# A change to a kernel

A Trainium2 kernel in raw Bass for eight cores. Each change is traced through the code before it is run; then its result is given, and at the end why.

## The inputs

From the reference program:

~~~python
kernel_name = 'mk_adaln_d1_jaxref_2048_7e5292'
~~~

The reference program's inputs, by name, type and shape, before any split over the cores:

~~~text
L0_attn_x: float32 [8, 2048, 2048]
L0_attn_Wq: float32 [2048, 2048]
L0_attn_Wk: float32 [2048, 512]
L0_attn_Wv: float32 [2048, 512]
L0_attn_Wo: float32 [2048, 2048]
L0_ffn_gate_w: float32 [2048, 6144]
L0_ffn_up_w: float32 [2048, 6144]
L0_ffn_down_w: float32 [6144, 2048]
L0_ffn_gate_scale: float32 [6144]
L0_ffn_up_scale: float32 [6144]
L0_ffn_down_scale: float32 [2048]
L0_c: float32 [8, 2048]
L0_wmod: float32 [2048, 12288]
~~~

## The kernel

This version passes the check below. Parts that the changes do not touch are left out, as marked.

~~~python
import math
from contextlib import ExitStack
import numpy as np
import concourse.bass as bass
import concourse.mybir as mybir
from concourse.bass_utils import run_bass_kernel_spmd
F32 = mybir.dt.float32
BF16 = mybir.dt.bfloat16
F8 = mybir.dt.float8e4
AF = mybir.ActivationFunctionType
ALU = mybir.AluOpType
AX = mybir.AxisListType
D = 2048
T = 2048
NK = 16
H, HK, HD = 16, 4, 128
I = 6144
NM = 48
EPS = 1e-5
QSCALE = 1.0 / math.sqrt(HD)
BIG = 1e30
SA, CA, GA_, SB, CB, GB_ = range(6)
_CACHE = {}
MODS = [(v, s) for s in range(4) for v in (SB, CB)]
MOD_STEP = [0, 1, 2, 3, 4, 5, 7, 8]
WB_SEQ = [["wv"] + [("m",) + MODS[i] for i in range(6)] + ["wq2"]
# ... lines 27 to 30 left out
    def put(tiles, first, slots):
        n = 16 * len(tiles)
        for i in range(n):
            sl = plan[first + i * slots // n]
            tile, kc = tiles[i // 16], i % 16
            if sl and sl[-1][0] == tile:
                sl[-1][2] = kc + 1
            else:
                sl.append([tile, kc, kc + 1])
# ... lines 40 to 48 left out
PLAN = attention_plan()
HEAD = ([("v", tc) for tc in range(8)]
# ... lines 51 to 53 left out
SA_BEHIND = {("k", 1, 1): 0, ("k", 1, 3): 1, ("v", 9): 2, ("v", 11): 3,
             ("k", 2, 1): 4, ("k", 2, 3): 5, ("v", 13): 6, ("v", 15): 7}
ROOTS = {("v", 1): (4,), ("v", 2): (5,), ("v", 3): (6, 7), ("k", 0, 0): (8,),
         ("k", 0, 1): (9,), ("k", 0, 2): (10,), ("k", 0, 3): (11,), ("v", 9): (12,), ("v", 10): (13,),
         ("v", 11): (14,), ("k", 2, 0): (15,)}
def dense_order():
    order = [("m", CA, s) for s in range(4)]
    for tile in HEAD:
        order.append(tile)
        if tile in SA_BEHIND:
            order.append(("sa", SA_BEHIND[tile]))
    order += [("b", 1), ("b", 0)] + [("q", 0, r) for r in range(4)]
    for sl in PLAN:
        order += [tile for tile, lo, hi in sl if hi == 16]
    order += [("wo", t) for t in range(4, 64)]
    return order
ORDER = dense_order()
IDX = {key: i for i, key in enumerate(ORDER)}
# ... lines 72 to 74 left out
STEPS = ["g1", "g5", "u1", "u5", "g6", "g2", "u6", "u2", "g7", "g3", "u7", "u3", "g4", "u4"]
NPAIR = 24
LN2_PAIRS = 8
GB_FIRST, GB_EACH = 1, 6
GB_ROW = [GB_FIRST + 3 * s + 2 for s in range(4)]
def gb_pair(h):
    return GB_FIRST + 3 * (h // 2) + (8 * (h % 2) + 7) // GB_EACH
def step_done(q, name):
    return 14 * q + STEPS.index(name) + 1
DN_LAG = [6 * tc // 8 for tc in range(8)]
NSL = 262
def pos(b):
    return (b + 2) % 4
def key_blocks(qc):
    return min(qc + 1, 5)
def build():
    nc = bass.Bass("TRN2", target_bir_lowering=False)
    stack = ExitStack()
    def dram(name, shape, dtype, kind):
        return nc.dram_tensor(name, shape, dtype, kind=kind).ap()
    xin = dram("x", [T, D], F32, "ExternalInput")
    wq = dram("wq", [4, 128, 16, 512], F32, "ExternalInput")
    wk = dram("wk", [1, 128, 16, 512], F32, "ExternalInput")
    wv = dram("wv", [1, 128, 16, 512], F32, "ExternalInput")
    wo = dram("wo", [4, 128, 16, 512], F32, "ExternalInput")
    wmod = dram("wmod", [20, 128, 16, 512], F32, "ExternalInput")
    wsa = dram("wsa", [8, 128, 16, 256], F32, "ExternalInput")
    gw = dram("gw", [NPAIR, 128, 4096], F32, "ExternalInput")
    uw = dram("uw", [NPAIR, 128, 4096], F32, "ExternalInput")
    dw = dram("dw", [4, 128, 48, 512], F32, "ExternalInput")
    c_p = dram("c_p", [128, 16], F32, "ExternalInput")
    gu_p = dram("gu_p", [128, 96], F32, "ExternalInput")
    ds_p = dram("ds_p", [1, D], F32, "ExternalInput")
    ident = dram("ident", [128, 128], F32, "ExternalInput")
    mask = dram("mask", [128, 2, 128], F32, "ExternalInput")
    yout = dram("y", [T, D], F32, "ExternalOutput")
    x1s = dram("x1s", [T, D], F32, "Internal")
    h2s = dram("h2s", [128, 2, 16, 512], BF16, "Internal")
    gbs = dram("gbs", [128, D], F32, "Internal")
    BASE, LIMIT = 16640, 229344
    def sb(name, shape, dtype, off):
        size = int(np.prod(shape[1:])) * mybir.dt.size(dtype)
        assert off % 32 == 0 and off + size <= LIMIT, (name, off, size)
        return nc.alloc_sbuf_tensor_at(name, shape, dtype, offset=off)
    O_S = BASE
    id_bf = sb("id_bf", [128, 128], BF16, O_S)
    s_mask = sb("s_mask", [128, 2, 128], BF16, O_S + 256)
    nmr = sb("nmr", [128, 32], F32, O_S + 768)
    cvec = sb("cvec", [128, 16], F32, O_S + 1536)
    csil = sb("csil", [128, 16], F32, O_S + 1600)
    gsus = sb("gsus", [128, 96], F32, O_S + 1664)
    modc = sb("modc", [128, 4, 16], F32, O_S + 2048)
    bn = sb("bn", [128, 2, 24], F32, O_S + 2304)
    mv = sb("mv", [128, 32, 2], F32, O_S + 2496)
    vare = sb("vare", [128, 32], F32, O_S + 2752)
    sd = sb("sd", [128, 32], F32, O_S + 2880)
    rstd = sb("rstd", [128, 32], F32, O_S + 3008)
    negmax = sb("negmax", [128, 2], F32, O_S + 3136)
    esum = sb("esum", [128, 2], F32, O_S + 3168)
    rsum = sb("rsum", [128, 2], F32, O_S + 3200)
    ones = sb("ones", [128, 128], F32, O_S + 3232)
    csilb = sb("csilb", [128, 16], BF16, O_S + 4288)
    sab = sb("sab", [128, 16], BF16, O_S + 4320)
    gac = sb("gac", [128, 3, 16], F32, O_S + 4352)
    bias = sb("bias", [128, 2, 4], F32, O_S + 4256)
    O_C = O_S + 4608
    gdi = sb("gdi", [128, 2, 4, 128], F32, O_C)
    wot = sb("wot", [128, 2, 512], F32, O_C)
    p5s = sb("p5s", [128, 2, 512], F32, O_C)
    yt = sb("yt", [128, 2, 512], F32, O_C)
    O_H = O_C + 4096
    h = sb("h", [128, 4, 16, 512], BF16, O_H)
    wos = sb("wos", [128, 4, 16, 512], BF16, O_H)
    fuse = sb("fuse", [128, NM, 1024], BF16, O_H)
    ds_b = sb("ds_b", [128, 4, 512], F32, O_H + 25 * 2048)
    gacc = sb("gacc", [128, 512], F32, O_H + 29 * 2048)
    gsg = sb("gsg", [128, 512], F32, O_H + 30 * 2048)
    grow = sb("grow", [128, 512], F32, O_H + 31 * 2048)
    O_A = O_H + 65536
    at = sb("at", [128, 4, 16, 512], BF16, O_A)
    O_K = O_A + 65536
    k_fm = [sb("k_fm%d" % g, [128, T], BF16, off) for g, off in
            enumerate((O_A + 45056, O_A + 61440, O_K + 4096, O_K + 12288))]
    v_two = [sb("v_two0", [128, 2, 8192], BF16, O_A + 12288),
             sb("v_two1", [128, 2, 4096], BF16, O_K)]
    ws = sb("ws", [128, 2, 8, 512], BF16, O_A + 16384)
    raw_at = (O_A + 40960, O_A + 57344, O_K + 8192)
    gu8 = [sb("gu8%d" % i, [128, 2, 16, 256], F8, off) for i, off in enumerate(raw_at)]
    ga_b = sb("ga_b", [128, D], F32, O_K)
    O_B = O_K + 16384
    wb = sb("wb", [128, 2, 16, 512], BF16, O_B)
    x1c = [sb("x1c%d" % i, [128, D], F32, off) for i, off in
           enumerate((O_B + 16384, O_B + 24576, O_K + 8192))]
    tw = [sb("tw%d" % i, [128, 8, 128], BF16,
             (O_B + 24576 if i < 4 else O_K) + i % 4 * 2048) for i in range(8)]
    gbr = sb("gbr", [128, 2, 512], F32, O_B + 24576 + 4096)
    O_Q = O_B + 32768
    q_fm = sb("q_fm", [128, 2, 4, 512], BF16, O_Q)
    s_p = sb("s_p", [128, 3, 640], BF16, O_Q + 8192)
    s_pt = sb("s_pt", [128, 2, 5, 4, 128], BF16, O_Q + 12032)
    h2st = sb("h2st", [128, 3, 512], BF16, O_Q + 16384)
    sy = sb("sy", [128, 4, 512], BF16, O_Q + 19456)
    yx = sb("yx", [128, 2, 512], F32, O_Q + 19456)
    h2b = [sb("h2b0", [128, 16, 512], BF16, O_B),
           sb("h2b1", [128, 16, 512], BF16, O_Q)]
    a11, a12 = h2b[0][:, 0:8, :], h2b[0][:, 8:16, :]
    a21, a22 = h2b[1][:, 0:8, :], h2b[1][:, 8:16, :]
    s1 = a21
    s2_b = sb("s2_b", [128, 8, 512], BF16, O_A + 49152)
    s3_b = sb("s3_b", [128, 8, 512], BF16, O_A + 32768)
    s4_b = sb("s4_b", [128, 8, 512], BF16, O_B + 16384)
    s2, s3, s4 = s2_b[:, :, :], s3_b[:, :, :], s4_b[:, :, :]
    wa = [sb("wa%d" % i, [128, 16, 512], BF16, off) for i, off in
          enumerate((O_Q, O_H + 16384, O_H + 32768, O_K))]
    sah = sb("sah", [128, 2, 16, 256], BF16, O_Q)
    xs = [sb("xs%d" % i, [128, D], F32, off) for i, off in
          enumerate((O_A + 4096, O_A + 20480, O_H + 49152, O_H + 57344))]
    wq0 = [sb("wq0%d" % i, [128, 8, 512], BF16, O_A + 16384 * i + 4096)
           for i in range(2)]
    xh_at = [O_A + 16384 * (2 + i // 3) + 4096 * (i % 3) for i in range(6)]
    xh_at += [O_A, O_A + 16384]
    xh1 = [sb("xh1%d" % i, [128, D], BF16, xh_at[i]) for i in range(8)]
    xh2 = [sb("xh2%d" % b, [128, 4, D], BF16, off) for b, off in
           enumerate((O_Q, O_A + 32768, O_A + 49152, O_A))]
    d8_at = [off + 4096 * i for off in raw_at for i in range(2)]
    d8_at += [O_K, O_K + 4096]
    d8 = [sb("d8%d" % i, [128, 8, 512], F8, off) for i, off in enumerate(d8_at)]
    PSf = nc.alloc_psum_tensor("PSf", [128, 4096], F32)
    def bank(i, w=512):
        return PSf[:, 512 * i:512 * i + w]
    def sem(name):
        return stack.enter_context(nc.semaphore(name))
    d_c = sem("d_c")
    d_k = sem("d_k")
    d_m = sem("d_m")
    d_x = [sem("d_x%d" % i) for i in range(4)]
    d_wa = [sem("d_wa%d" % i) for i in range(4)]
    d_sah = [sem("d_sah%d" % i) for i in range(2)]
    d_wq0 = sem("d_wq0")
    d_wb = [sem("d_wb%d" % i) for i in range(2)]
    d_wo = [sem("d_wo%d" % i) for i in range(4)]
    d_ws = [sem("d_ws%d" % i) for i in range(2)]
    d_gs = sem("d_gs")
    d_gb = [sem("d_gb%d" % i) for i in range(2)]
    d_xr = [sem("d_xr%d" % i) for i in range(3)]
    d_x1 = [sem("d_x1%d" % i) for i in range(3)]
    d_gu = [sem("d_gu%d" % i) for i in range(3)]
    d_d8 = [sem("d_d8%d" % i) for i in range(8)]
    d_ds = sem("d_ds")
    d_hs = [sem("d_hs%d" % i) for i in range(3)]
    d_h2 = [sem("d_h2%d" % i) for i in range(2)]
    d_yx = [sem("d_yx%d" % i) for i in range(2)]
    d_y = [sem("d_y%d" % i) for i in range(2)]
    c_sil = sem("c_sil")
    dv = sem("dv")
    c_bf = sem("c_bf")
    ln_var = sem("ln_var")
    ln_sd = sem("ln_sd")
    ln_rs = sem("ln_rs")
    ln_xh = sem("ln_xh")
    ln_mm = sem("ln_mm")
    ln_ea = sem("ln_ea")
    ln_ed = sem("ln_ed")
    l2_mm = sem("l2_mm")
    l2_ev = sem("l2_ev")
    sa_bf = sem("sa_bf")
    hs_d = sem("hs_d")
    kb_d = sem("kb_d")
    kb_p = sem("kb_p")
    dt_mm = sem("dt_mm")
    dt_fr = [sem("dt_fr%d" % i) for i in range(2)]
    at_qk = sem("at_qk")
    at_mx = sem("at_mx")
    at_ex = sem("at_ex")
    at_nm = sem("at_nm")
    at_tr = sem("at_tr")
    at_te = sem("at_te")
    at_av = sem("at_av")
    at_ae = sem("at_ae")
    wo_x1 = sem("wo_x1")
    ga_di = sem("ga_di")
    one_ok = sem("one_ok")
    gb_st = sem("gb_st")
    gb_rd = sem("gb_rd")
    sa_ok = sem("sa_ok")
    tw_ok = sem("tw_ok")
    wp_mm = sem("wp_mm")
    wx_a = sem("wx_a")
    wx_d = sem("wx_d")
    gu_si = sem("gu_si")
    gu_fu = sem("gu_fu")
    gb_mm = sem("gb_mm")
    gb_ok = sem("gb_ok")
    dn_pc = sem("dn_pc")
    dn_mm = sem("dn_mm")
    dn_ev = sem("dn_ev")
    dn_y = sem("dn_y")
    def slab(w, i):
        return w[i, :, :, :]
    def mod_slab(v, s):
        return wmod[4 * v + s - 4, :, :, :]
    def done(*tile):
        return IDX[tile] + 1
    def freed(e, *tile):
        t = IDX[tile]
        e.wait_ge(dt_fr[t % 2], t // 2 + 1)
    def landed(*what):
        key = what[0] if len(what) == 1 else what
        for slot in range(2):
            if key in WB_SEQ[slot]:
                return slot, 16 * (WB_SEQ[slot].index(key) + 1)
    def x1_landed(e):
        e.wait_ge(d_x1[0], 96)
        e.wait_ge(d_x1[1], 80)
        e.wait_ge(d_x1[2], 80)
    def sync_program(e):
        e.dma_start(cvec[:, :], c_p).then_inc(d_c, 16)
        e.dma_start(gsus[:, :], gu_p).then_inc(d_c, 16)
        for n in range(16):
            if n == 4:
                e.wait_ge(d_wb[0], 16)
            if n >= 4:
                e.wait_ge(ln_xh, n - 3)
            e.dma_start(xs[n % 4][:, :],
                        xin[n * 128:(n + 1) * 128, :]).then_inc(d_x[n % 4], 16)
        def load_x(tc):
            e.dma_start(x1c[tc % 3][:, :], xin[tc * 128:(tc + 1) * 128, :]
                        ).then_inc(d_xr[tc % 3], 16)
        def store_h2(i):
            e.wait_ge(l2_ev, i + 1)
            i -= 32
            e.dma_start(h2s[:, i // 16, i % 16, :],
                        h2st[:, i % 3, :]).then_inc(d_hs[i % 3], 16)
        e.wait_ge(dt_mm, done("q", 15, 3))
        load_x(0)
        load_x(1)
        e.wait_ge(at_av, 64)
        load_x(2)
        for w in range(64):
            tc = w // 4
            if w % 4 == 3:
                e.wait_ge(wo_x1, w + 1)
                e.dma_start(x1s[tc * 128:(tc + 1) * 128, :],
                            x1c[tc % 3][:, :]).then_inc(d_x1[tc % 3], 16)
                if 1 <= tc and tc + 2 < 16:
                    e.wait_ge(d_x1[(tc - 1) % 3], 16 * ((tc - 1) // 3 + 1))
                    e.wait_ge(ln_xh, 16 + tc)
                    load_x(tc + 2)
            if w in LN2_WO:
                for i in range(*LN2_WO[w]):
                    if i >= 32:
                        store_h2(i)
        e.wait_ge(dt_mm, done("wo", 63))
        for s in range(4):
            e.dma_start(ds_b[:, s, :], ds_p[:, s * 512:(s + 1) * 512]
                        .partition_broadcast(128)).then_inc(d_ds, 16)
        for p in range(NPAIR):
            if p < LN2_PAIRS:
                store_h2(48 + 2 * p)
                store_h2(49 + 2 * p)
            if p in GB_ROW:
                s = GB_ROW.index(p)
                e.wait_ge(gb_ok, s + 1)
                e.dma_start(gbs[:, s * 512:(s + 1) * 512], grow[:, :]
                            ).then_inc(d_gs, 16)
        e.wait_ge(d_hs[0], 16 * 11)
        e.wait_ge(d_hs[1], 16 * 11)
        e.wait_ge(d_hs[2], 16 * 10)
        x1_landed(e)
        e.wait_ge(d_gs, 64)
        for f in range(2):
            def load_yx(t):
                g = 32 * f + t
                s, tok = t // 8, f * 1024 + t % 8 * 128
                if g >= 2:
                    e.wait_ge(dn_y, g - 1)
                e.dma_start(yx[:, g % 2, :],
                            x1s[tok:tok + 128, s * 512:(s + 1) * 512]
                            ).then_inc(d_yx[g % 2], 16)
            def load_gbr(s):
                if s >= 2:
                    e.wait_ge(dn_ev, 32 * f + 8 * (s - 1))
                e.dma_start(gbr[:, s % 2, :], gbs[:, s * 512:(s + 1) * 512]
                            ).then_inc(d_gb[s % 2], 16)
            e.wait_ge(wp_mm, 14 * NPAIR * (f + 1))
            load_gbr(0)
            load_gbr(1)
            e.wait_ge(gu_fu, 4 * NPAIR * (f + 1))
            load_yx(0)
            load_yx(1)
            for t in range(32):
                g = 32 * f + t
                s, tok = t // 8, f * 1024 + t % 8 * 128
                e.wait_ge(dn_y, g + 1)
                e.dma_start(yout[tok:tok + 128, s * 512:(s + 1) * 512],
                            yt[:, g % 2, :]).then_inc(d_y[g % 2], 16)
                if t + 2 < 32:
                    load_yx(t + 2)
                if t in (7, 15):
                    load_gbr(t // 8 + 2)
                if f == 0 and t in (2, 4):
                    b = t // 2 - 1
                    e.dma_start(h2b[b][:, :, :], h2s[:, b, :, :]).then_inc(d_h2[b], 16)
        e.wait_ge(d_y[0], 512)
        e.wait_ge(d_y[1], 512)
    def gpsimd_program(e):
        e.dma_start(id_bf[:, :], ident).then_inc(d_k, 16)
        e.dma_start(s_mask[:, :, :], mask).then_inc(d_m, 16)
        def load_ca(s):
            e.dma_start(wa[s][:, :, :], mod_slab(CA, s)
                        ).then_inc(d_wa[s], 16)
        def load_sa(i):
            if i < 2:
                e.wait_ge(dt_mm, done("m", CA, 0))
            else:
                e.wait_ge(dt_mm, done("sa", i - 2))
            e.dma_start(sah[:, i % 2, :, :], slab(wsa, i)
                        ).then_inc(d_sah[i % 2], 16)
        def load_wb(slot, part):
            e.dma_start(wb[:, slot, :, :], part).then_inc(d_wb[slot], 16)
        def load_mod(v, s):
            load_wb(landed("m", v, s)[0], mod_slab(v, s))
        for s in range(4):
            load_ca(s)
        load_wb(0, slab(wv, 0))
        e.wait_ge(d_x[3], 32)
        load_wb(1, slab(wk, 0))
        for i in range(8):
            load_sa(i)
        e.wait_ge(ln_xh, 16)
        for i in range(2):
            e.dma_start(wq0[i][:, :, :], wq[0, :, 8 * i:8 * i + 8, :]
                        ).then_inc(d_wq0, 16)
        e.wait_ge(dt_mm, done("b", 1))
        load_wb(1, slab(wq, 1))
        e.wait_ge(dt_mm, done("b", 0))
        load_mod(*MODS[0])
        freed(e, "b", 1)
        for g in range(1, 4):
            e.tensor_scalar(k_fm[g][:, :], k_fm[g][:, :], bias[:, 1, g:g + 1], None,
                            ALU.add).then_inc(kb_p, 1)
        for i in range(1, 3):
            e.wait_ge(dt_mm, done("m", *MODS[i - 1]))
# ... lines 418 to 431 left out
        for s in range(4):
# ... lines 433 to 436 left out
            e.dma_start(wos[:, s, :, :], slab(wo, s)).then_inc(d_wo[s], 16)
        def load_gu(q):
            for i, w in enumerate((gw, uw)):
                e.dma_start(gu8[q % 3][:, i, :, :],
                            w[q % NPAIR, :, :].rearrange("p (c n) -> p c n", c=16)
                            ).then_inc(d_gu[q % 3], 16)
        def pair_read(q):
            e.wait_ge(wp_mm, 14 * (q + 1))
        def load_d8(n):
            f, s, pc = n // 24, n % 24 // 6, n % 6
            o = n - 8
            if n % 24 < 8:
                pair_read(24 * f + min(21 + n % 24 // 2, 23))
            if o >= 0:
                if o % 6 == 5:
                    e.wait_ge(dn_mm, 8 * (o // 6 + 1))
                else:
                    e.wait_ge(dn_pc, 5 * (o // 6) + o % 6 + 1)
            e.dma_start(d8[n % 8][:, :, :],
                        dw[s, :, 8 * pc:8 * pc + 8, :]).then_inc(
                            d_d8[n % 8], 16)
        def load_gb(h):
            if h >= 2:
                e.wait_ge(gb_st, 8 * (h - 1))
            s, k = h // 2, h % 2
            e.dma_start(ws[:, h % 2, :, :],
                        mod_slab(GB_, s)[:, 8 * k:8 * k + 8, :]).then_inc(d_ws[h % 2], 16)
        e.wait_ge(l2_mm, 32)
        load_gu(0)
        e.wait_ge(l2_mm, 48)
        load_gu(1)
        e.wait_ge(dt_mm, done("wo", 63))
        load_gb(0)
        load_gb(1)
        e.wait_ge(ln_xh, 31)
        e.wait_ge(d_x1[2], 80)
        load_gu(2)
        for p in range(3, NPAIR):
            for h in range(6):
                if gb_pair(h) + 3 == p:
                    load_gb(h + 2)
            pair_read(p - 3)
            load_gu(p)
        for n in range(24):
            load_d8(n)
        e.wait_ge(dn_mm, 24)
        load_gu(NPAIR)
        e.wait_ge(dn_mm, 28)
        load_gu(NPAIR + 1)
        e.wait_ge(dn_mm, 32)
        load_gu(NPAIR + 2)
        for p in range(3, NPAIR):
            pair_read(NPAIR + p - 3)
            load_gu(NPAIR + p)
        for n in range(24, 48):
            load_d8(n)
    def tensor_program(e):
        def four(dst, chunks, dc):
            for c in range(4):
                mm = e.transpose(dst.bitcast(BF16)[:, c * 128:(c + 1) * 128],
                                 chunks[c][:, dc * 128:(dc + 1) * 128], id_bf[:, :])
            return mm
        def ln1_tile(L):
            b, dc = LN1[L]
            if dc == 0:
                e.wait_ge(ln_xh, 4 * (b + 1))
            if L >= 4:
                e.wait_ge(ln_ea if L % 2 == 0 else ln_ed, L // 2 - 1)
            k = b % 2 * 4
            four(bank(L % 4), xh1[k:k + 4], dc).then_inc(ln_mm, 1)
        def ln2_tile(i, base):
            b, dc = i // 16, i % 16
            if dc == 0:
                e.wait_ge(ln_xh, 20 + 4 * b)
            if 4 <= i < 48:
                e.wait_ge(l2_ev, i - 3)
            four(bank(base), [xh2[b][:, c, :] for c in range(4)], dc
                 ).then_inc(l2_mm, 1)
        def columns(out, w, vec, n, lo=0, hi=16):
            for i in range(lo * n, hi * n):
                j, kc = i // 16, i % 16
                mm = e.matmul(out[:, j:j + 1], w[:, kc, j * 128:(j + 1) * 128],
                              vec[:, kc:kc + 1], start=(kc == 0), stop=(kc == 15))
            return mm
        def dense(tile, lo=0, hi=16):
            t = IDX[tile]
            out = bank(6 + t % 2)
            if lo == 0 and t >= 2:
                e.wait_ge(dt_fr[t % 2], t // 2)
            if tile[0] == "m" and tile[1] == CA:
                s = tile[2]
# ... lines 528 to 688 left out
        def fresh(b):
            e.matmul(bank(b), id_bf[:, :], a11[:, 0, :], start=True, stop=True,
                     skip_group_check=True)
        def product(b, w, act, begin, end):
            for kc in range(8):
                mm = e.matmul(bank(b), w[kc], act[:, kc, :], start=(begin and kc == 0),
                              stop=(end and kc == 7), skip_group_check=True)
            mm.then_inc(wp_mm, 1)
        def raw(q, i, k, n):
            return [gu8[q % 3][:, i, 8 * k + c, 128 * n:128 * (n + 1)] for c in range(8)]
        def summed(i):
            return [tw[i][:, c, :] for c in range(8)]
        def free_gate(q, n, b):
            if q == NPAIR:
                e.wait_ge(dn_ev, 25 + b)
            elif q > 0:
                e.wait_ge(gu_si, 4 * (q - 1) + n)
        def free_up(q, n, b):
            if q == NPAIR:
                e.wait_ge(dn_ev, 25 + b)
            elif q > 0:
                e.wait_ge(gu_fu, 4 * (q - 1) + n)
        def pair(q):
            f, p = q // NPAIR, q % NPAIR
# ... lines 713 to 765 left out
            if q < LN2_PAIRS:
                e.wait_ge(gu_fu, 4 * q + 1)
                ln2_tile(49 + 2 * q, 4)
            if f == 0 and p in GB_ROW:
# ... lines 770 to 783 left out
        for f in range(2):
            for p in range(NPAIR):
                pair(NPAIR * f + p)
            for rnd in range(24 + DN_LAG[7]):
                for tc in range(8):
                    n = rnd - DN_LAG[tc]
                    if n < 0 or n >= 24:
                        continue
# ... lines 792 to 795 left out
                    if tc == 0 and s == 0:
                        e.wait_ge(gu_fu, 4 * NPAIR * f + 16 * (pc + 1))
                    if n == 0 and tc < 4:
                        e.wait_ge(gu_si, 4 * NPAIR * (f + 1) - (3, 1, 0, 2)[tc])
                    elif n == 0:
                        e.wait_ge(gu_fu, 4 * NPAIR * (f + 1))
                    q = 8 * (4 * f + s) + tc
                    if pc == 0 and q >= 8:
                        e.wait_ge(dn_ev, q - 7)
                    for mi in range(8):
                        m = pc * 8 + mi
# ... lines 807 to 810 left out
                    if pc == 5:
                        mm.then_inc(dn_mm, 1)
                    elif tc == 7:
                        mm.then_inc(dn_pc, 1)
    def vector_program(e):
        own = [0]
        def mark(ins):
            own[0] += 1
            ins.then_inc(dv, 1)
        def settle():
            e.wait_ge(dv, own[0])
        def spread(n):
            settle()
            mark(e.bn_aggr(mv[:, n, :], bn[:, n % 2, :]))
            settle()
            e.tensor_scalar(vare[:, n:n + 1], mv[:, n, 1:2], EPS, None,
                            ALU.add).then_inc(ln_var, 1)
        def stats(n, tile):
            for i in range(4):
                mark(e.bn_stats(bn[:, n % 2, 6 * i:6 * i + 6],
                                tile[:, 512 * i:512 * (i + 1)]))
            spread(n)
        def inverse(n):
            e.wait_ge(ln_sd, n + 1)
            mark(e.reciprocal(rstd[:, n:n + 1], sd[:, n:n + 1]))
            settle()
        def ln1_chunk(n):
            e.wait_ge(d_x[n % 4], 16 * (n // 4 + 1))
            stats(n, xs[n % 4])
        def ln1_normal(n):
            inverse(n)
            if n in (8, 12):
                e.wait_ge(ln_mm, 16 if n == 8 else 32)
            e.tensor_scalar(xh1[n % 8][:, :], xs[n % 4][:, :], mv[:, n, 0:1],
                            rstd[:, n:n + 1], ALU.subtract,
                            ALU.mult).then_inc(ln_xh, 1)
        def ln1_evict(L):
            b, dc = LN1[L]
            e.wait_ge(ln_mm, L + 1)
            e.tensor_scalar(h[:, b, dc, :], bank(L % 4).bitcast(BF16)[:, 0:512],
                            modc[:, 1, dc:dc + 1], None, ALU.mult
                            ).then_inc(ln_ed, 1)
        def column_evict(tile, dst, plus=0.0):
            t = IDX[tile]
            e.wait_ge(dt_mm, t + 1)
            e.tensor_scalar(dst, bank(6 + t % 2, dst.shape[1]), plus, None,
                            ALU.add).then_inc(dt_fr[t % 2], 1)
        def mod_columns(v, s):
            dst = gac[:, 0, :] if v == GA_ else modc[:, {CA: 1, SB: 2, CB: 3}[v], :]
            column_evict(("m", v, s), dst[:, 4 * s:4 * s + 4],
                         1.0 if v in (CA, CB) else 0.0)
        e.memset(ones[:, :], 1.0).then_inc(one_ok, 1)
        e.wait_ge(c_sil, 1)
        e.wait_ge(d_c, 32)
        e.tensor_scalar(csilb[:, :], csil[:, :], 0.0, None, ALU.add).then_inc(c_bf, 1)
        def ln1_block(b):
            ln1_chunk(4 * b)
            for n in range(4 * b, 4 * b + 4):
                if n % 4 < 3:
                    ln1_chunk(n + 1)
                ln1_normal(n)
# ... lines 872 to 903 left out
        freed(e, "sa", 7)
        e.tensor_scalar(sab[:, :], modc[:, 0, :], 0.0, None, ALU.add).then_inc(sa_bf, 1)
        def shift(b, dc):
            e.tensor_scalar(h[:, b, dc, :], h[:, b, dc, :], modc[:, 0, dc:dc + 1],
                            None, ALU.add).then_inc(hs_d, 1)
        for b in range(3):
            for dc in range(16):
                shift(b, dc)
        def q_evict(j, r):
            t = IDX["q", j, r]
            e.wait_ge(dt_mm, t + 1)
            e.tensor_scalar(q_fm[:, j % 2, r, :], bank(6 + t % 2), -QSCALE, None,
                            ALU.mult).then_inc(dt_fr[t % 2], 1)
        def gate_row(dst, src, sg):
            settle()
            mark(e.tensor_scalar(sg, src, 0.0, 2.0, ALU.is_ge, ALU.mult))
            settle()
            return e.scalar_tensor_tensor(dst, sg, 1.0, src, ALU.subtract, ALU.mult)
        def ga_gate():
            x, sg, a = (gac[:, i, :] for i in range(3))
            for s in range(4):
                freed(e, "m", GA_, s)
            mark(gate_row(a, x, sg))
            settle()
            mark(e.tensor_scalar(a, a, 0.25, None, ALU.max))
            settle()
            mark(e.scalar_tensor_tensor(a, sg, 1.0, a, ALU.subtract, ALU.mult))
            settle()
        def ga_diagonals(q):
            if q >= 2:
                e.wait_ge(dt_mm, done("row", q - 2))
            for kc in range(4):
                ins = e.tensor_scalar(gdi[:, q % 2, kc, :], id_bf[:, :],
                                      gac[:, 2, 4 * q + kc:4 * q + kc + 1], None,
                                      ALU.mult)
            ins.then_inc(ga_di, 1)
        def ga_evict(q):
            t = IDX["row", q]
            e.wait_ge(dt_mm, t + 1)
            e.tensor_scalar(ga_b[:, q * 512:(q + 1) * 512], bank(6 + t % 2), 0.0, None,
                            ALU.add).then_inc(dt_fr[t % 2], 1)
        def wo_evict(w):
            tc, s = w // 4, w % 4
# ... lines 947 to 955 left out
            if s == 0:
                e.wait_ge(d_xr[tc % 3], 16 * (tc // 3 + 1))
            e.tensor_tensor(x1, wot[:, w % 2, :], x1, ALU.add).then_inc(wo_x1, 1)
            e.wait_ge(wo_x1, w + 1)
            mark(e.bn_stats(bn[:, tc % 2, 6 * s:6 * s + 6], x1))
            if s == 3:
                spread(16 + tc)
        def ln2_scale(n):
            inverse(n)
            e.tensor_scalar(nmr[:, n:n + 1], mv[:, n, 0:1], rstd[:, n:n + 1], -1.0,
                            ALU.mult, ALU.mult).then_inc(ln_rs, 1)
# ... lines 967 to 970 left out
        e.tensor_scalar(k_fm[0][:, :], k_fm[0][:, :], bias[:, 1, 0:1], None,
                        ALU.add).then_inc(kb_d, 1)
        for r in range(4):
            q_evict(0, r)
        for m in range(NSL):
# ... lines 976 to 997 left out
            if m >= 7 and (m - 7) % 4 == 0 and m - 7 < 256:
# ... lines 999 to 1001 left out
                e.tensor_scalar(
                    at[:, pos(qc // 4), 4 * g:4 * g + 4,
                       qc % 4 * 128:(qc % 4 + 1) * 128],
                    bank(5).rearrange("p (a b) -> p a b", a=4),
                    bias[:, 0, g:g + 1], None, ALU.add).then_inc(at_ae, 1)
            for tile, lo, hi in PLAN[m]:
                if hi < 16:
# ... lines 1009 to 1019 left out
        def s_three():
            e.tensor_tensor(s3, a11, a21, ALU.subtract).then_inc(sa_ok, 1)
        def s_one(f):
            e.wait_ge(sa_ok, 4 * f + 1)
            e.tensor_tensor(s1, a21, a22, ALU.add).then_inc(sa_ok, 1)
        def s_two(f):
            e.wait_ge(sa_ok, 4 * f + 2)
            e.tensor_tensor(s2, s1, a11, ALU.subtract).then_inc(sa_ok, 1)
        def s_four(f):
            e.wait_ge(sa_ok, 4 * f + 3)
            e.tensor_tensor(s4, a12, s2, ALU.subtract).then_inc(sa_ok, 1)
        def weight_sum(q, i):
            g = 8 * q + i
            r = gu8[q % 3]
            k = i % 2
            b11, b12 = r[:, k, 0:8, 0:128], r[:, k, 0:8, 128:256]
            b21, b22 = r[:, k, 8:16, 0:128], r[:, k, 8:16, 128:256]
            t = tw[i][:, :, :]
            if i < 2:
                e.wait_ge(d_gu[q % 3], 32 * (q // 3 + 1))
            if i in (2, 3, 6, 7):
                e.wait_ge(tw_ok, g - 1 if i < 4 else g - 3)
            if q > 0:
                e.wait_ge(wp_mm, step_done(q - 1, ("g5", "u5", "g6", "u6",
                                                   "g7", "u7", "g4", "u4")[i]))
            if i < 2:
                ins = e.tensor_tensor(t, b12, b11, ALU.subtract)
            elif i < 4:
                ins = e.tensor_tensor(t, b22, tw[i - 2][:, :, :], ALU.subtract)
            elif i < 6:
                ins = e.tensor_tensor(t, b22, b12, ALU.subtract)
            else:
                ins = e.tensor_tensor(t, b21, tw[i - 4][:, :, :], ALU.subtract)
            ins.then_inc(tw_ok, 1)
        def plus_p5(q, i):
            e.wait_ge(wx_a, 6 * q + 5 + i)
            e.tensor_tensor(bank(1 + 4 * i), bank(1 + 4 * i), p5s[:, i, :],
                            ALU.add).then_inc(wx_d, 1)
        def corner(q, i):
            e.wait_ge(wp_mm, step_done(q, ("g7", "u7")[i]))
            e.tensor_tensor(bank(3 + 4 * i), bank(2 + 4 * i), p5s[:, i, :],
                            ALU.add).then_inc(wx_d, 1)
        def fuse_tile(q, k, b, step, m, tt):
            m += 2 * (q % NPAIR)
            e.wait_ge(gu_si, 4 * q + k + 1)
            if step is None:
                e.wait_ge(wx_d, 4 * q + 4)
            else:
                e.wait_ge(wp_mm, step_done(q, step))
            e.scalar_tensor_tensor(
                fuse[:, m, tt * 512:(tt + 1) * 512], bank(b), gsus[:, 48 + m:49 + m],
                sy[:, k, :], ALU.mult, ALU.mult).then_inc(gu_fu, 1)
        def gb_steps(q, a, b):
            s, third = divmod(q - GB_FIRST, 3)
            for kc in range(GB_EACH * third + a, min(GB_EACH * third + b, 16)):
# ... lines 1075 to 1084 left out
                else:
                    e.wait_ge(gb_st, i)
                    ins = e.scalar_tensor_tensor(gacc[:, :], src, csil[:, kc:kc + 1],
                                                 gacc[:, :], ALU.mult, ALU.add)
                ins.then_inc(gb_st, 1)
        def gb_row(s):
# ... lines 1091 to 1094 left out
                e.wait_ge(d_gs, 16 * s)
            settle()
            mark(e.tensor_scalar(sg, bank(3), 0.0, 2.0, ALU.is_ge, ALU.mult))
            settle()
            e.scalar_tensor_tensor(dst, sg, 1.0, bank(3), ALU.subtract,
                                   ALU.mult).then_inc(gb_rd, 1)
            e.wait_ge(gb_rd, s + 1)
            mark(e.scalar_tensor_tensor(dst, dst, 0.25, ds_b[:, s, :],
                                        ALU.max, ALU.mult))
            settle()
            e.scalar_tensor_tensor(dst, sg, 1.0, dst, ALU.subtract,
                                   ALU.mult).then_inc(gb_ok, 1)
        for w in range(4, 64):
            wo_evict(w)
            if w % 4 == 0:
                ln2_scale(15 + w // 4)
            if w == 45:
                e.wait_ge(l2_ev, 32)
                e.wait_ge(l2_mm, 32)
                s_three()
            if w == 47:
                s_one(0)
            if w == 58:
                e.wait_ge(ln_xh, 30)
                e.wait_ge(d_x1[1], 80)
            if 58 <= w < 62:
                weight_sum(0, w - 58)
            if w == 62:
                e.wait_ge(l2_mm, 48)
                s_two(0)
        ln2_scale(31)
        for i in (4, 5, 6, 7):
            weight_sum(0, i)
        for f in range(2):
            if f == 1:
                for i in range(2, 7):
                    weight_sum(NPAIR, i)
            for p in range(NPAIR):
                q = NPAIR * f + p
                if q == 15:
                    e.wait_ge(d_gs, 64)
                if q == 16:
                    e.wait_ge(l2_mm, 64)
                more = p + 1 < NPAIR
                if q > 0:
                    weight_sum(q, 7)
                if f == 0:
                    gb_steps(q, 0, 1)
                if more:
                    weight_sum(q + 1, 0)
                if f == 0:
                    gb_steps(q, 1, 3)
                if more:
                    weight_sum(q + 1, 1)
                if q == 0:
                    e.wait_ge(ln_xh, 32)
                    e.wait_ge(d_x1[0], 96)
                    s_four(0)
                if more:
                    weight_sum(q + 1, 2)
                plus_p5(q, 0)
                if f == 0:
                    gb_steps(q, 3, 4)
                if more:
                    weight_sum(q + 1, 3)
                plus_p5(q, 1)
                fuse_tile(q, 0, 4, "u2", 0, 0)
                corner(q, 0)
                if more:
                    weight_sum(q + 1, 4)
                if f == 0:
                    gb_steps(q, 4, 6)
                corner(q, 1)
                if f == 0 and p in GB_ROW:
                    gb_row(GB_ROW.index(p))
                fuse_tile(q, 1, 7, None, 1, 1)
                if more:
                    weight_sum(q + 1, 5)
                fuse_tile(q, 2, 5, "u3", 1, 0)
                if more:
                    weight_sum(q + 1, 6)
                fuse_tile(q, 3, 6, "u4", 0, 1)
            for t in range(32):
                g = 32 * f + t
                s = t // 8
                e.wait_ge(dn_mm, g + 1)
                if g >= 2:
                    e.wait_ge(d_y[g % 2], 16 * (g // 2))
                if t % 8 == 0:
                    e.wait_ge(d_gb[s % 2], 32 * f + 16 * (s // 2 + 1))
                e.tensor_tensor(yt[:, g % 2, :], bank(t % 8), gbr[:, s % 2, :],
                                ALU.mult).then_inc(dn_ev, 1)
                e.wait_ge(dn_ev, g + 1)
                e.wait_ge(d_yx[g % 2], 16 * (g // 2 + 1))
                e.tensor_tensor(yt[:, g % 2, :], yt[:, g % 2, :], yx[:, g % 2, :],
                                ALU.add).then_inc(dn_y, 1)
                if f == 0 and t in (16, 17, 18, 19):
                    if t == 16:
                        e.wait_ge(d_h2[0], 16)
                        e.wait_ge(d_h2[1], 16)
                        s_three()
                    elif t == 17:
                        s_one(1)
                    elif t == 18:
                        s_two(1)
                    else:
                        s_four(1)
                if f == 0 and t == 29:
                    weight_sum(NPAIR, 0)
                    weight_sum(NPAIR, 1)
    def scalar_program(e):
        def root(n):
            e.wait_ge(ln_var, n + 1)
            e.sqrt(sd[:, n:n + 1], vare[:, n:n + 1]).then_inc(ln_sd, 1)
        def ln1_evict(L):
            b, dc = LN1[L]
            e.wait_ge(ln_mm, L + 1)
            e.activation(h[:, b, dc, :], bank(L % 4).bitcast(BF16)[:, 0:512],
                         AF.Identity, bias=0.0,
                         scale=modc[:, 1, dc:dc + 1]).then_inc(ln_ea, 1)
        def ln2_normal(n):
            e.wait_ge(ln_rs, n - 15)
            e.activation(xh2[n // 4 - 4][:, n % 4, :], x1c[(n - 16) % 3][:, :],
                         AF.Identity, bias=nmr[:, n:n + 1],
                         scale=rstd[:, n:n + 1]).then_inc(ln_xh, 1)
        def ln2_evict(i, base):
            b, dc = i // 16, i % 16
            e.wait_ge(l2_mm, i + 1)
            if b < 2:
                dst = h2b[b][:, dc, :]
            else:
# ... lines 1226 to 1232 left out
        def v_evict(tc):
            t = IDX["v", tc]
            e.wait_ge(dt_mm, t + 1)
            for i in range(2):
                ins = e.copy(v_two[i][:, :, tc * 128:(tc + 1) * 128],
                             bank(6 + t % 2)[:, i * 256:(i + 1) * 256]
                             .rearrange("p (a b) -> p a b", a=2))
            ins.then_inc(dt_fr[t % 2], 1)
        def k_evict(tt, kh):
            t = IDX["k", tt, kh]
            e.wait_ge(dt_mm, t + 1)
            e.copy(k_fm[kh][:, tt * 512:(tt + 1) * 512],
                   bank(6 + t % 2)).then_inc(dt_fr[t % 2], 1)
# ... lines 1246 to 1276 left out
                e.copy(s_pt[:, quad % 2, 0:nb, it % 4, :],
                       bank(4).bitcast(BF16)[:, 0:128 * nb].rearrange(
                           "p (a b) -> p a b", a=nb)).then_inc(at_te, 1)
            if m < 256:
                w = 128 * key_blocks(m // 4 % 16)
                e.wait_ge(at_mx, m + 1)
                if m >= 3:
                    e.wait_ge(at_tr, m - 2)
                e.activation(s_p[:, m % 3, 0:w],
                             PSf[:, m % 2 * 1024:m % 2 * 1024 + w],
                             AF.Exp, bias=negmax[:, m % 2:m % 2 + 1],
                             scale=-1.0,
                             accum_out=esum[:, m % 2:m % 2 + 1]).then_inc(at_ex, 1)
        e.wait_ge(at_av, 64)
        for w in range(3, 64):
            if w % 4 == 3:
                root(16 + w // 4)
            if w % 4 == 1 and w >= 5:
                ln2_normal(15 + w // 4)
            if w in LN2_WO:
                for i in range(*LN2_WO[w]):
                    ln2_evict(i, i % 4)
        ln2_normal(31)
        def spare(q, i):
            e.wait_ge(wp_mm, step_done(q, ("g1", "u1")[i]))
            if q == NPAIR:
                e.wait_ge(dn_ev, (26, 30)[i])
            elif q > 0:
                e.wait_ge((gu_si, gu_fu)[i], 4 * (q - 1) + 3)
            e.copy(bank(1 + 4 * i), bank(4 * i)).then_inc(wx_a, 1)
        def keep_p5(q, i):
            e.wait_ge(wp_mm, step_done(q, ("g5", "u5")[i]))
            if q == 0:
                e.wait_ge(wo_x1, 64)
            elif q == NPAIR:
                e.wait_ge(d_y[0], 256)
                e.wait_ge(d_y[1], 256)
            else:
                e.wait_ge(wx_d, 4 * (q - 1) + 3 + i)
            e.copy(p5s[:, i, :], bank(3 + 4 * i)).then_inc(wx_a, 1)
        def spare_six(q, i):
            e.wait_ge(wp_mm, step_done(q, ("g6", "u6")[i]))
            if q == NPAIR:
                e.wait_ge(dn_ev, (27, 31)[i])
            elif q > 0:
                e.wait_ge((gu_si, gu_fu)[i], 4 * q)
            e.copy(bank(2 + 4 * i), bank(1 + 4 * i)).then_inc(wx_a, 1)
        def gate_tile(q, k, b, step, m):
            m += 2 * (q % NPAIR)
            if step is None:
                e.wait_ge(wx_d, 4 * q + 3)
            else:
                e.wait_ge(wp_mm, step_done(q, step))
            if q == NPAIR and k == 0:
                e.wait_ge(dn_y, 32)
            elif q > 0:
                e.wait_ge(gu_fu, 4 * (q - 1) + k + 1)
            e.activation(sy[:, k, :], bank(b), AF.Silu, bias=0.0,
                         scale=gsus[:, m:m + 1]).then_inc(gu_si, 1)
        for q in range(2 * NPAIR):
            spare(q, 0)
            keep_p5(q, 0)
            spare(q, 1)
            keep_p5(q, 1)
            spare_six(q, 0)
            gate_tile(q, 0, 0, "g2", 0)
            spare_six(q, 1)
            if q < LN2_PAIRS:
                ln2_evict(48 + 2 * q, 0)
            gate_tile(q, 1, 3, None, 1)
            gate_tile(q, 2, 1, "g3", 1)
            if q < LN2_PAIRS:
                ln2_evict(49 + 2 * q, 4)
            gate_tile(q, 3, 2, "g4", 0)
    with nc.Block() as block:
        block.sync(sync_program)
        block.gpsimd(gpsimd_program)
        block.tensor(tensor_program)
        block.vector(vector_program)
        block.scalar(scalar_program)
    stack.close()
    return nc
def _host_consts():
    i = np.arange(128)[:, None]
    j = np.arange(128)[None, :]
    mask = np.zeros((128, 2, 128), np.float32)
    mask[:, 0, :] = np.where(j > i, 0.0, BIG)
    mask[:, 1, :] = np.where(j <= i, 0.0, BIG)
    return mask, np.eye(128, dtype=np.float32)
def kernel(**inputs):
# ... lines 1367 to 1372 left out
    def slabs(a, n=512):
        a = np.asarray(a, np.float32)
        return f32(a.reshape(a.shape[0] // 128, 128, a.shape[1] // n, n)
                   .transpose(2, 1, 0, 3))
# ... lines 1377 to 1406 left out
~~~

## The check

Each version is built for the chip and then run in the instruction-level simulator with its race detector on. The run must end, and the outputs must be finite and agree with the reference within bounds. A version can fail by a data race, a semaphore race, a deadlock, NaN or inf, wrong values, a read of memory that it has not written, or a refusal by the build. The simulator fills memory that was never written with NaN and refuses most reads of bytes that still belong to an earlier tile. The race detector takes semaphore waits and drains, with what follows from them, as order. Queue order serves between TensorE's matmuls and transposes, except in the row-tile case below; on another engine it does not order a compute instruction's write after an earlier compute instruction's read, whatever the distance. It also counts as data races, when nothing orders them, two engines on one PSUM bank and 32-partition quadrant, reads included; two matmuls from different row tiles of one tiling mode into one bank and quadrant; and two Pool instructions in which different Q7 cores both read or both write the same 16 partitions, the cores being counted from each operand's start partition. A wait on an engine's compute instruction covers its earlier compute instructions. Most reads of SBUF or PSUM bytes last written under another tensor's name are refused, padding included.

## Change 1, to the kernel above

~~~diff
--- before.py
+++ after.py
@@ -108,7 +108,6 @@
     ident = dram("ident", [128, 128], F32, "ExternalInput")
     mask = dram("mask", [128, 2, 128], F32, "ExternalInput")
     yout = dram("y", [T, D], F32, "ExternalOutput")
-    x1s = dram("x1s", [T, D], F32, "Internal")
     h2s = dram("h2s", [128, 2, 16, 512], BF16, "Internal")
     gbs = dram("gbs", [128, D], F32, "Internal")
     BASE, LIMIT = 16640, 229344
@@ -141,7 +140,7 @@
     gdi = sb("gdi", [128, 2, 4, 128], F32, O_C)
     wot = sb("wot", [128, 2, 512], F32, O_C)
     p5s = sb("p5s", [128, 2, 512], F32, O_C)
-    yt = sb("yt", [128, 2, 512], F32, O_C)
+    yt_a = sb("yt_a", [128, 2, 512], F32, O_C)
     O_H = O_C + 4096
     h = sb("h", [128, 4, 16, 512], BF16, O_H)
     wos = sb("wos", [128, 4, 16, 512], BF16, O_H)
@@ -174,7 +173,8 @@
     s_pt = sb("s_pt", [128, 2, 5, 4, 128], BF16, O_Q + 12032)
     h2st = sb("h2st", [128, 3, 512], BF16, O_Q + 16384)
     sy = sb("sy", [128, 4, 512], BF16, O_Q + 19456)
-    yx = sb("yx", [128, 2, 512], F32, O_Q + 19456)
+    yt_b = sb("yt_b", [128, 2, 512], F32, O_Q + 19456)
+    yt = [yt_a[:, 0, :], yt_a[:, 1, :], yt_b[:, 0, :], yt_b[:, 1, :]]
     h2b = [sb("h2b0", [128, 16, 512], BF16, O_B),
            sb("h2b1", [128, 16, 512], BF16, O_Q)]
     a11, a12 = h2b[0][:, 0:8, :], h2b[0][:, 8:16, :]
@@ -223,8 +223,7 @@
     d_ds = sem("d_ds")
     d_hs = [sem("d_hs%d" % i) for i in range(3)]
     d_h2 = [sem("d_h2%d" % i) for i in range(2)]
-    d_yx = [sem("d_yx%d" % i) for i in range(2)]
-    d_y = [sem("d_y%d" % i) for i in range(2)]
+    d_y = [sem("d_y%d" % i) for i in range(4)]
     c_sil = sem("c_sil")
     dv = sem("dv")
     c_bf = sem("c_bf")
@@ -268,7 +267,6 @@
     dn_pc = sem("dn_pc")
     dn_mm = sem("dn_mm")
     dn_ev = sem("dn_ev")
-    dn_y = sem("dn_y")
     def slab(w, i):
         return w[i, :, :, :]
     def mod_slab(v, s):
@@ -314,7 +312,7 @@
             tc = w // 4
             if w % 4 == 3:
                 e.wait_ge(wo_x1, w + 1)
-                e.dma_start(x1s[tc * 128:(tc + 1) * 128, :],
+                e.dma_start(yout[tc * 128:(tc + 1) * 128, :],
                             x1c[tc % 3][:, :]).then_inc(d_x1[tc % 3], 16)
                 if 1 <= tc and tc + 2 < 16:
                     e.wait_ge(d_x1[(tc - 1) % 3], 16 * ((tc - 1) // 3 + 1))
@@ -343,14 +341,6 @@
         x1_landed(e)
         e.wait_ge(d_gs, 64)
         for f in range(2):
-            def load_yx(t):
-                g = 32 * f + t
-                s, tok = t // 8, f * 1024 + t % 8 * 128
-                if g >= 2:
-                    e.wait_ge(dn_y, g - 1)
-                e.dma_start(yx[:, g % 2, :],
-                            x1s[tok:tok + 128, s * 512:(s + 1) * 512]
-                            ).then_inc(d_yx[g % 2], 16)
             def load_gbr(s):
                 if s >= 2:
                     e.wait_ge(dn_ev, 32 * f + 8 * (s - 1))
@@ -359,24 +349,15 @@
             e.wait_ge(wp_mm, 14 * NPAIR * (f + 1))
             load_gbr(0)
             load_gbr(1)
-            e.wait_ge(gu_fu, 4 * NPAIR * (f + 1))
-            load_yx(0)
-            load_yx(1)
             for t in range(32):
-                g = 32 * f + t
-                s, tok = t // 8, f * 1024 + t % 8 * 128
-                e.wait_ge(dn_y, g + 1)
-                e.dma_start(yout[tok:tok + 128, s * 512:(s + 1) * 512],
-                            yt[:, g % 2, :]).then_inc(d_y[g % 2], 16)
-                if t + 2 < 32:
-                    load_yx(t + 2)
                 if t in (7, 15):
                     load_gbr(t // 8 + 2)
                 if f == 0 and t in (2, 4):
+                    e.wait_ge(dn_ev, t + 1)
                     b = t // 2 - 1
                     e.dma_start(h2b[b][:, :, :], h2s[:, b, :, :]).then_inc(d_h2[b], 16)
-        e.wait_ge(d_y[0], 512)
-        e.wait_ge(d_y[1], 512)
+        for i in range(4):
+            e.wait_ge(d_y[i], 256)
     def gpsimd_program(e):
         e.dma_start(id_bf[:, :], ident).then_inc(d_k, 16)
         e.dma_start(s_mask[:, :, :], mask).then_inc(d_m, 16)
@@ -477,19 +458,40 @@
                     load_gb(h + 2)
             pair_read(p - 3)
             load_gu(p)
-        for n in range(24):
-            load_d8(n)
-        e.wait_ge(dn_mm, 24)
-        load_gu(NPAIR)
+        def add_y(f, s, tc):
+            g = 32 * f + 8 * s + tc
+            tok = f * 1024 + tc * 128
+            e.wait_ge(dn_ev, g + 1)
+            e.dma_start(yout[tok:tok + 128, s * 512:(s + 1) * 512], yt[g % 4],
+                        accum_op=ALU.add).then_inc(d_y[g % 4], 16)
+        def add_round(f, n):
+            for s in range(4):
+                for tc in range(8):
+                    if 6 * s + 13 + DN_LAG[tc] == n:
+                        add_y(f, s, tc)
+        x1_landed(e)
+        for n in range(32):
+            if n < 24:
+                load_d8(n)
+            if n == 30:
+                e.wait_ge(dn_mm, 24)
+                load_gu(NPAIR)
+            add_round(0, n)
         e.wait_ge(dn_mm, 28)
         load_gu(NPAIR + 1)
+        add_round(0, 32)
+        add_round(0, 33)
         e.wait_ge(dn_mm, 32)
         load_gu(NPAIR + 2)
+        for n in range(34, 38):
+            add_round(0, n)
         for p in range(3, NPAIR):
             pair_read(NPAIR + p - 3)
             load_gu(NPAIR + p)
-        for n in range(24, 48):
-            load_d8(n)
+        for n in range(38):
+            if n < 24:
+                load_d8(24 + n)
+            add_round(1, n)
     def tensor_program(e):
         def four(dst, chunks, dc):
             for c in range(4):
@@ -1178,16 +1180,12 @@
                 g = 32 * f + t
                 s = t // 8
                 e.wait_ge(dn_mm, g + 1)
-                if g >= 2:
-                    e.wait_ge(d_y[g % 2], 16 * (g // 2))
+                if g >= 4:
+                    e.wait_ge(d_y[g % 4], 16 * (g // 4))
                 if t % 8 == 0:
                     e.wait_ge(d_gb[s % 2], 32 * f + 16 * (s // 2 + 1))
-                e.tensor_tensor(yt[:, g % 2, :], bank(t % 8), gbr[:, s % 2, :],
+                e.tensor_tensor(yt[g % 4], bank(t % 8), gbr[:, s % 2, :],
                                 ALU.mult).then_inc(dn_ev, 1)
-                e.wait_ge(dn_ev, g + 1)
-                e.wait_ge(d_yx[g % 2], 16 * (g // 2 + 1))
-                e.tensor_tensor(yt[:, g % 2, :], yt[:, g % 2, :], yx[:, g % 2, :],
-                                ALU.add).then_inc(dn_y, 1)
                 if f == 0 and t in (16, 17, 18, 19):
                     if t == 16:
                         e.wait_ge(d_h2[0], 16)
@@ -1309,8 +1307,8 @@
             if q == 0:
                 e.wait_ge(wo_x1, 64)
             elif q == NPAIR:
-                e.wait_ge(d_y[0], 256)
-                e.wait_ge(d_y[1], 256)
+                e.wait_ge(d_y[0], 128)
+                e.wait_ge(d_y[1], 128)
             else:
                 e.wait_ge(wx_d, 4 * (q - 1) + 3 + i)
             e.copy(p5s[:, i, :], bank(3 + 4 * i)).then_inc(wx_a, 1)
@@ -1328,7 +1326,8 @@
             else:
                 e.wait_ge(wp_mm, step_done(q, step))
             if q == NPAIR and k == 0:
-                e.wait_ge(dn_y, 32)
+                e.wait_ge(d_y[2], 128)
+                e.wait_ge(d_y[3], 128)
             elif q > 0:
                 e.wait_ge(gu_fu, 4 * (q - 1) + k + 1)
             e.activation(sy[:, k, :], bank(b), AF.Silu, bias=0.0,
~~~

### Trace

1. Hunks in order.
 - `x1s` is dropped; x1 rows are stored to `yout` under `d_x1`.
 - `yt` becomes `yt_a` at O_C (bytes of `p5s`).
 - `yx` becomes `yt_b` at O_Q+19456 (bytes of `sy`); `yt` is a list of four [128,512] views.
 - `d_yx` and `dn_y` go; `d_y` has four semaphores.
 - Sync loses `load_yx`, the y stores and their waits, gains `e.wait_ge(dn_ev, t + 1)` before the `h2b` reloads, and ends on four `d_y` waits of 256.
 - Pool gains `add_y`, `add_round`, `x1_landed(e)`, interleaved with `load_d8` and `load_gu`.
 - Vector's eviction loop waits `d_y[g % 4]` from g=4 and drops the `yx` add.
 - Scalar's `keep_p5` and `gate_tile` at q=24 wait `d_y` at 128.

2. x1 in `yout`. Is the accumulate ordered after the plain store? Pool runs `x1_landed(e)`: 96, 80, 80. Chunks tc%3==0 are 0,3,...,15, six stores, 96; the other two classes have five, 80. All 16 stores have landed before any add. Each `yout` element gets one store and one add, since (f, s, tc) names each 128x512 block once. Closed by `x1_landed`.

3. Operand legality. The accumulate is issued from GpSimd, F32 to F32; the Trainium skill says accumulating DMAs belong to the software path on GpSimd, so the engine is right. `yt_a` is 2*512*4 = 4096 bytes in O_C's 4096; `yt_b` ends at O_Q+23552, as `yx` did. No growth.

4. `yt_b` over `sy`. Can vector's write at g=2 meet an earlier read of `sy`? The readers are vector's `fuse_tile`, the last giving gu_fu=96. Vector waits `dn_mm` at g+1. Tensor, at s=0 and tc=0, waits `gu_fu, 4 * NPAIR * f + 16 * (pc + 1)`, which at pc=5 is 96. So dn_mm=1 implies gu_fu=96, before g=0. The same chain covers `p5s` under `yt_a`. The other direction at q=24: `keep_p5` waits d_y[0], d_y[1] at 128 and `gate_tile` waits d_y[2], d_y[3] at 128. Each residue class has 8 adds among g=0..31, giving 8*16=128. The reuse is ordered.

5. Removed waits in sync. The `h2b` reloads at t=2 and 4 formerly followed dn_y; now they follow dn_ev 3 and 5, plus `wp_mm` 336 earlier. `h2b1` spans O_Q to O_Q+16384, below `yt_b`. `load_gbr(2)` still waits dn_ev 8. No new overlap here.

6. Add order. DN_LAG = [6*tc//8] = 0,0,1,2,3,3,4,5. `add_round` fires at n = 6s+13+lag: s=0 gives tc0, tc1 at 13, tc2 at 14, tc3 at 15, tc4, tc5 at 16, tc6 at 17, tc7 at 18; s=1 starts at 19; s=3 ends at 36. All 32 are issued in g order, within the ranges 0..31, 32, 33, 34..37. So the count on each `d_y` is in slot order, and one add per slot is in flight because vector waits for it before refilling.

7. Does the four-slot ring have progress? The chain must be run across three engines for f=0.
 - Vector at g=4: `d_y[0]` >= 16*(4//4) = 16, so add g=0 must be complete before this eviction gives dn_ev=5.
 - Pool: add g=0 is issued by `add_round(0, 13)`, after `load_d8(13)`, and so after `load_d8(12)`.
 - `load_d8(12)`: o=4, 4%6 is not 5, so it waits `dn_pc` >= 5*0+4+1 = 5.
 - dn_pc is incremented by tc=7 on pieces other than 5. The fifth increment is tc=7, piece 4. Its round is 4+DN_LAG[7] = 9.
 - Tensor, round 9, runs tc in order 0..7. tc=4 has n = 9-3 = 6. The lines giving s and pc from n (792 to 795) are left out; `load_d8` names piece n by `s = n % 24 // 6` and `pc = n % 6`, and 24 rounds carry four s of six pieces, so piece 6 is s=1, pc=0.
 - There q = 8*1+4 = 12, and `if pc == 0 and q >= 8: e.wait_ge(dn_ev, q - 7)` asks dn_ev >= 5.

8. Closing the loop. Tensor in round 9 stops at tc=4 until dn_ev=5; vector gives dn_ev=5 only after d_y[0]=16; Pool gives that only after `load_d8(12)`; Pool waits there for tc=7 in round 9, which follows tc=4 on the tensor queue. Can any of the links be met otherwise? The only increments of `d_y[0]` are in `add_y`, and the only add of g=0 is at n=13. `dn_ev` is incremented only by the vector eviction, in g order. `load_d8(13)` would block as well: o=5 asks dn_mm >= 8, whose eighth increment is tc=7 at round 10. So the cycle has no escape.

9. Do the engines reach that point? Rounds 0 to 8: s=1 tiles tc0, tc1 at round 6 need dn_ev 1 and 2, tc2 at round 7 needs 3, tc3 at round 8 needs 4. Evictions g=0..3 have no `d_y` wait and need dn_mm 1..4, from rounds 5, 5, 6, 7, plus `d_gb`, from sync's unchanged `load_gbr(0)`. Loads through 11 ask at most dn_pc 4 (o=3, round 8). All met, so round 9 is reached. In the earlier version Pool's loads did not sit behind y stores: sync stored y independently, so the cycle did not exist.

10. The four slots cover g=0..3, but the bank turnover at tc=4 needs g=4 evicted while Pool's first add is scheduled eight rounds behind its own load index, and loads run only three rounds ahead of consumption. The stall is fixed by program order, not by timing. Accumulates, `yout` ordering and the aliases showed no earlier fault. Forecast: the run stops in the first down-projection, tensor on `dn_ev` 5, vector on `d_y[0]` 16, Pool on `dn_pc` 5.

Verdict before the run: it deadlocks (chance of passing: 4 in 100).

### Result

The version deadlocked.

~~~text
DeadlockException: Deadlock detected!
simulate(): machine quiescent with 5 timeline(s) still parked — deadlock:
  Core 0: PE waits for DVE, DVE waits for PL, PL waits for PE.
  Core 0: PE is stuck at I-12696 (EventSemaphore, just before kernel.py:809): dn_ev (Sem195) is 4 and must be >= 5. DVE I-22579 (TensorTensor, kernel.py:1187) would add 1, but comes 1 instruction after I-22578, where DVE is stuck; 59 more instructions would add to it.
  Core 0: DVE is stuck at I-22578 (EventSemaphore, just before kernel.py:1187): d_y0 (Sem148) is 0 and must be >= 16. PL I-549 (DMACopy, kernel.py:465) would add 16, but comes 5 instructions after I-544, where PL is stuck; 15 more instructions would add to it.
  Core 0: PL is stuck at I-544 (EventSemaphore, just before kernel.py:436): dn_pc (Sem193) is 4 and must be >= 5. PE I-12729 (Matmult, kernel.py:809) would add 1, but comes 33 instructions after I-12696, where PE is stuck; 35 more instructions would add to it.
  Core 0: ACT is stuck at I-26238 (EventSemaphore, just before kernel.py:1304): wp_mm (Sem186) is 336 and must be >= 337. PE I-13812 (Matmult, kernel.py:696) would add 1, but comes 1116 instructions after I-12696, where PE is stuck; 335 more instructions would add to it.
  Core 0: SP is stuck at I-340 (EventSemaphore, just before kernel.py:358): dn_ev (Sem195) is 4 and must be >= 5. DVE I-22579 (TensorTensor, kernel.py:1187) would add 1, but comes 1 instruction after I-22578, where DVE is stuck; 59 more instructions would add to it.
~~~

## Trying a fix

Steps 7 and 8 found this cycle: PE on dn_ev 5, DVE on d_y0 16, Pool on dn_pc 5 in load_d8(12). The offset 13 exceeds the workable 5 to 11; 8 fits both halves. Separately, removing the dn_ev waits uncovered gbr reads before weight_sum(24, 3).

~~~diff
--- before.py
+++ after.py
@@ -468,5 +468,5 @@
             for s in range(4):
                 for tc in range(8):
-                    if 6 * s + 13 + DN_LAG[tc] == n:
+                    if 6 * s + 8 + DN_LAG[tc] == n:
                         add_y(f, s, tc)
         x1_landed(e)
@@ -1130,4 +1130,5 @@
         for f in range(2):
             if f == 1:
+                e.wait_ge(dn_ev, 32)
                 for i in range(2, 7):
                     weight_sum(NPAIR, i)
~~~

Offset 8 makes each add follow the load that waits for the same round, so slots free before bank turnover. The last add falls at 31; load_gu(24) still precedes add 30, which vector needs. The wait for 32 orders evictions 30 and 31, which read gbr slot 1, before tw[3] overwrites it. Remaining risk lies in left-out lines or an alias hidden by the deadlock. Chance of passing: 85 in 100.

The patched version passed the check.

The pass confirms that the patched version ends without the cycle. It was not run on a chip, and the `gbr` hunk had no run of its own. The patch cures the fault, but `load_gu(25)` and `load_gu(26)` now stand behind all first-half adds. "The workable 5 to 11" holds for the slots alone: add g=30 must follow `load_gu(24)`, because vector evicts g=30 only after `weight_sum(NPAIR, 0)`, which waits for that load. With that load at n=30, 8 is the floor. "Each add" is false: ten adds per half have no `load_d8` at their index.

## Why change 1 failed

The rule comes from the code and the message: each wait can be met only behind the next one, on queues that keep program order. Before the change sync stored y, so Pool's loads never stood before a store on one queue. A chip would hang too; the Trainium skill says a DMA's semaphore wait is held on the issuing sequencer and names unsatisfiable waits as a cause of hangs.

The trace in hindsight. The forecast was right, and steps 7 and 8 decided it. Step 7 took s and pc from `load_d8`, since the lines for them are left out; the place where PE stopped is what that reading predicts. The result also bears out step 9: round 9 is reached.

One gap: the trace did not ask what the removed vector line `e.wait_ge(dn_ev, g + 1)` ordered besides the `yx` add. It also kept the late `gbr` reads before `weight_sum(NPAIR, 3)`, which writes `tw[3]` over the same bytes. Without it, by the code's offsets and the `tw_ok` wait, the reads at g=30 and g=31 are unordered. The deadlock stopped the run before that point, and no run shows the race; the patched version restores the order with `e.wait_ge(dn_ev, 32)`.

To carry over. When stores that free a small ring of slots move onto a queue that also issues gated loads, find for each reused slot which load waits precede its store, and check that none needs work that itself waits for that slot. Check also that the store does not wait for work that needs a load queued behind it.
